# Computing the edge places with a stationary sliding weight window that accumulates all groups in one PSUM bank, then transposing once; helper for pacing the gathers reworked

A Trainium2 kernel in raw Bass, reviewed for correctness before it was run.

## The reference

~~~python
import numpy as np
import jax
import jax.numpy as jnp
def _softmax(x, axis=-1):
    return jax.nn.softmax(x, axis=axis)
def _gelu(x):
    return jax.nn.gelu(x, approximate=True)
def _silu(x):
    return jax.nn.silu(x)
def _sigmoid(x):
    return jax.nn.sigmoid(x)
def _layernorm(x, axis=-1, eps=1e-05):
    m = jnp.mean(x, axis=axis, keepdims=True)
    v = jnp.var(x, axis=axis, keepdims=True)
    return (x - m) / jnp.sqrt(v + eps)
def _scatter_add(tgt, idx, src, axis=0):
    return tgt.at[idx].add(src)
def _segment_sum(src, seg, n):
    return jax.ops.segment_sum(src, seg, n)
kernel_name = 'mk_gnn_resnorm_d2_gnn_r64_44184e'
def setup_inputs(seed: int=0):
    np.random.seed(seed)
    _w = jnp.asarray
    def _rec_inputs():
        import jax
        import jax.numpy as jnp
        _gk = jax.random.key(seed)
        x = -0.000202 + 1 * jax.random.normal(jax.random.fold_in(_gk, 1), (100000, 128), jnp.float32)
        src = jax.random.randint(jax.random.fold_in(_gk, 2), (25000,), 0, 100000, jnp.int32)
        dst = jnp.minimum((100000 * jax.random.uniform(jax.random.fold_in(_gk, 3), (25000,)) ** 2.0).astype(jnp.int32), 99999)
        _o = jnp.argsort(dst, stable=True)
        src = src[_o]
        dst = dst[_o]
        return (x, src, dst)
    x, src, dst = _rec_inputs()
    def _L0_gnn_setup():
        import jax, jax.numpy as jnp
        import numpy as np
        N_NODES = 50000
        N_EDGES = 9375
        D_IN = 128
        D_OUT = 128
        key = jax.random.key(seed)
        k1, k2, k3, k4 = jax.random.split(key, 4)
        x = jax.random.normal(k1, (N_NODES, D_IN), dtype=jnp.float32)
        edge_index = jax.random.randint(k2, (2, N_EDGES), 0, N_NODES, dtype=jnp.int64)
        W1 = jax.random.normal(k3, (2 * D_IN, D_OUT), dtype=jnp.float32) * (1.0 / np.sqrt(2 * D_IN))
        b1 = jnp.zeros((D_OUT,), dtype=jnp.float32)
        W2 = jax.random.normal(k4, (D_OUT, D_OUT), dtype=jnp.float32) * (1.0 / np.sqrt(D_OUT))
        b2 = jnp.zeros((D_OUT,), dtype=jnp.float32)
        return {'x': x, 'edge_index': edge_index, 'W1': W1, 'b1': b1, 'W2': W2, 'b2': b2}
    _L0_gnn_all = _L0_gnn_setup()
    _L0_gnn_in = {k: v for k, v in _L0_gnn_all.items() if k in ('W1', 'b1', 'W2', 'b2')}
    del _L0_gnn_all
    def _L1_gnn_setup():
        import jax, jax.numpy as jnp
        import numpy as np
        N_NODES = 50000
        N_EDGES = 12500
        D_IN = 128
        D_OUT = 128
        key = jax.random.key(seed)
        ks = jax.random.split(key, 8)
        x = jax.random.normal(ks[0], (N_NODES, D_IN), dtype=jnp.float32)
        edge_index = jax.random.randint(ks[1], (2, N_EDGES), 0, N_NODES, dtype=jnp.int64)
        s = 1.0 / np.sqrt(D_IN)
        so = 1.0 / np.sqrt(D_OUT)
        W1 = jax.random.uniform(ks[2], (D_IN, D_OUT), jnp.float32, -s, s)
        b1 = jax.random.uniform(ks[3], (D_OUT,), jnp.float32, -s, s)
        W2 = jax.random.uniform(ks[4], (D_OUT, D_OUT), jnp.float32, -so, so)
        b2 = jax.random.uniform(ks[5], (D_OUT,), jnp.float32, -so, so)
        Wres = jax.random.uniform(ks[6], (D_IN, D_OUT), jnp.float32, -s, s)
        bres = jax.random.uniform(ks[7], (D_OUT,), jnp.float32, -s, s)
        return {'x': x, 'edge_index': edge_index, 'W1': W1, 'b1': b1, 'W2': W2, 'b2': b2, 'Wres': Wres, 'bres': bres}
    _L1_gnn_all = _L1_gnn_setup()
    _L1_gnn_in = {k: v for k, v in _L1_gnn_all.items() if k in ('W1', 'b1', 'W2', 'b2', 'Wres', 'bres')}
    del _L1_gnn_all
    return {'x': x, 'src': src, 'dst': dst, 'L0_gnn_W1': _L0_gnn_in['W1'], 'L0_gnn_b1': _L0_gnn_in['b1'], 'L0_gnn_W2': _L0_gnn_in['W2'], 'L0_gnn_b2': _L0_gnn_in['b2'], 'L1_gnn_W1': _L1_gnn_in['W1'], 'L1_gnn_b1': _L1_gnn_in['b1'], 'L1_gnn_W2': _L1_gnn_in['W2'], 'L1_gnn_b2': _L1_gnn_in['b2'], 'L1_gnn_Wres': _L1_gnn_in['Wres'], 'L1_gnn_bres': _L1_gnn_in['bres']}
def reference(x, src, dst, L0_gnn_W1, L0_gnn_b1, L0_gnn_W2, L0_gnn_b2, L1_gnn_W1, L1_gnn_b1, L1_gnn_W2, L1_gnn_b2, L1_gnn_Wres, L1_gnn_bres):
    import jax
    import jax.numpy as jnp
    def _L0_gnn_ref(x, edge_index, W1, b1, W2, b2):
        import jax, jax.numpy as jnp
        import numpy as np
        N_NODES = 50000
        N_EDGES = 9375
        D_IN = 128
        D_OUT = 128
        row, col = (edge_index[0], edge_index[1])
        x_col = x[col]
        feat = jnp.concatenate([x_col, x[row] - x_col], axis=-1)
        h = jax.nn.relu(feat @ W1 + b1)
        messages = h @ W2 + b2
        out = jax.ops.segment_max(messages, col, num_segments=x.shape[0])
        out = jnp.where(jnp.isneginf(out), jnp.zeros_like(out), out)
        return out
    def _L1_gnn_ref(x, edge_index, W1, b1, W2, b2, Wres, bres):
        import jax, jax.numpy as jnp
        import numpy as np
        N_NODES = 50000
        N_EDGES = 12500
        D_IN = 128
        D_OUT = 128
        src = edge_index[0]
        dst = edge_index[1]
        agg = jax.ops.segment_sum(x[src], dst, num_segments=x.shape[0])
        h = x + agg
        h = jnp.maximum(h @ W1 + b1, 0.0) @ W2 + b2
        res = x @ Wres + bres
        return res + h
    edge_index = jnp.stack([src, dst])
    x = _layernorm(x + _L0_gnn_ref(x, edge_index, L0_gnn_W1, L0_gnn_b1, L0_gnn_W2, L0_gnn_b2), axis=-1)
    x = _layernorm(x + _L1_gnn_ref(x, edge_index, L1_gnn_W1, L1_gnn_b1, L1_gnn_W2, L1_gnn_b2, L1_gnn_Wres, L1_gnn_bres), axis=-1)
    return x
_drawn_inputs = setup_inputs
def setup_inputs(seed=0):
    import zlib
    import numpy as np
    out = dict(_drawn_inputs(seed))
    spreads = {'L0_gnn_b1': (0.0, 0.32), 'L0_gnn_b2': (0.0, 0.1)}
    factors = {'L1_gnn_b1': 3.307}
    for name, (base, spread) in spreads.items():
        noise = np.random.default_rng([zlib.crc32(name.encode()), seed]).standard_normal(out[name].shape)
        drawn = base * np.exp(spread * noise) if base else spread * noise
        out[name] = jnp.asarray(drawn.astype(out[name].dtype))
    for name, factor in factors.items():
        out[name] = (out[name] * factor).astype(out[name].dtype)
    return out
~~~

## The kernel before

This version passed the check below.

Parts that the change does not touch are left out, as marked.

~~~python
from contextlib import ExitStack
import concourse.bass as bass
from concourse import mybir
FP32 = mybir.dt.float32
BF16 = mybir.dt.bfloat16
FP16 = mybir.dt.float16
I32 = mybir.dt.int32
ALU = mybir.AluOpType
ACT = mybir.ActivationFunctionType
AX = mybir.AxisListType
P = 128
EPS = 1e-5
TILES = 4
ROWS = TILES * P
SLOTS = 4
BIG = 1 << 21
LOWEST = -3.0e38
PART = 512
def gnn_program(nc, x, src, dst, e_w1, e_b1, e_w2, e_b2, w1, b1, w2, b2, wres, bres, out):
    N, D = x.shape
    E = src.shape[0]
    UNITS = -(-N // ROWS)
    BODIES = UNITS // SLOTS
    assert UNITS == BODIES * SLOTS and N % 32 == 0
    GROUPS = -(-E // ROWS)
    OF_PARITY = [len(range(q, GROUPS, 2)) for q in range(2)]
    ETILES = GROUPS * TILES
    FULL = E // P
    REST = E - FULL * P
    STEPS = GROUPS + 3
    HEAD = 8
    FIRST_A = HEAD + STEPS
    BORDER = FIRST_A + GROUPS // 2
    FIRST_B = BORDER + SLOTS
    FIRST_C = FIRST_B + STEPS
    SRC_FIRST = GROUPS - 7
    LAST = BODIES - 1
    assert FIRST_C + SLOTS < UNITS and D == P and N <= PART * PART
    ctx = ExitStack()
    with ctx:
        def sb(name, shape, dt=FP32):
            return ctx.enter_context(nc.sbuf_tensor(name, shape, dt))
        def ps(name):
            return ctx.enter_context(nc.psum_tensor(name, [P, ROWS], FP32))
        def sem(name):
            return ctx.enter_context(nc.semaphore(name))
        def sems(name, n):
            return [sem(f"{name}{i}") for i in range(n)]
        x1e_table = nc.dram_tensor("x1e_table", [2 * GROUPS * ROWS, D], FP32, kind="Internal").ap()
        x1eT_spill = nc.dram_tensor("x1eT_spill", [P, GROUPS * ROWS], FP32, kind="Internal").ap()
        src_dram = nc.dram_tensor("src_dram", [ETILES, P], FP32, kind="Internal").ap()
        mask_dram = nc.dram_tensor("mask_dram", [2, ETILES, P], BF16, kind="Internal").ap()
# ... lines 53 to 64 left out
        eps_col = sb("eps_col", [P, 1])
        shared = sb("shared", [P, 6, ROWS])
        index_rows = shared[:, :, :].rearrange("p n d -> p (n d)")[:, 0:20 * P]
        index_rows = index_rows.rearrange("p (a n h e) -> p a n h e", a=2, n=5, h=2)
        idx_in = index_rows[:, 0].bitcast(I32)
# ... lines 70 to 73 left out
        WHOLE = E // ROWS
# ... lines 75 to 86 left out
        junk = sb("junk", [P, 2, ROWS])
        edge_rows = sb("edge_rows", [P, ETILES * P])
        xd_rows = sb("xd_rows", [P, SLOTS, ROWS])
        xsT = sb("xsT", [P, 2, ROWS])
        xdT = sb("xdT", [P, 2, ROWS])
        ehT = sb("ehT", [P, 2, ROWS])
        x1eT = sb("x1eT", [P, 2, ROWS])
        scanT, zT, x1e_rows = shared[:, 0:2, :], shared[:, 2:4, :], shared[:, 4:6, :]
        mask = sb("mask", [P, 2, ROWS], BF16)
        bn_z = sb("bn_z", [P, TILES, 6])
        bn_x = sb("bn_x", [P, 2, TILES, 6])
        mv_e = sb("mv_e", [P, 2, 2 * TILES, 2])
        sd_e = sb("sd_e", [P, 2, 2 * TILES])
        rs_e = sb("rs_e", [P, 2, 2 * TILES])
        zsT_sum = scanT
        sumT = xsT
        eh2T = ehT
        src_bc = sb("src_bc", [P, SLOTS, ROWS])
        steps = shared[:, 2:6, :].bitcast(FP16).rearrange("p n (h d) -> p n h d", h=2)
        match = sb("match", [P, 2, ROWS], FP16)
        deltas = sb("deltas", [P, 2, 2, P], FP16)
        first = sb("first", [P, 2])
        place_w = sb("place_w", [P, 4], FP16)
        row_number = sb("row_number", [P, 1], I32)
        src_value, valid = ehT[:, 0, 0:2 * P], ehT[:, 0, 2 * P:4 * P]
        int_parts = ehT[:, 1, :].bitcast(I32).rearrange("p (a n) -> p a n", a=2)
        parts = x1eT[:, 0, :].rearrange("p (a n) -> p a n", a=2)
        parts_above = x1eT[:, 1, :].rearrange("p (a n) -> p a n", a=2)
        places = shared[:, 0, 0:2 * ETILES].rearrange("p (n c) -> p n c", c=2)
        own_row, to_match = shared[:, 1, 0:ETILES], shared[:, 1, ETILES:2 * ETILES]
        psT = ps("psT")
        psH = ps("psH")
        psY = [ps("psY0"), ps("psY1")]
        psE = [ps(f"psE{i}") for i in range(4)]
        s_w = sem("weights_loaded")
        s_i = sem("indices_loaded")
        s_is = sem("src_indices_loaded")
        s_iz = sem("index_pads_written")
        s_last = sem("last_dst_loaded")
        s_c = sem("constants_built")
        s_turn = sem("scatter_turn")
# ... lines 128 to 132 left out
        s_above = sem("parts_above_loaded")
        s_deltas = sem("deltas_built")
        s_place = sem("places_ready")
        s_rown = sem("row_numbers_written")
        s_paused = sem("pauses_taken")
        s_issued = sem("descriptors_written")
        s_own = sem("own_rows_written")
        src_loaded = sems("src_loaded", SLOTS)
        steps_done = sem("steps_done")
        cand_done = sem("cand_done")
        match_done = sem("match_done")
        pos_done = sem("pos_done")
        places_done = sem("places_done")
        x_loaded = sems("x_loaded", SLOTS)
        stored = sems("stored", SLOTS)
        bn1_done = sem("bn1_done")
        var1_done = sem("var1_done")
        x1_done = sem("x1_done")
        t_done = sem("t_done")
        xT_done = sem("xT_done")
        w1_done = sem("w1_done")
        hT_done = sem("hT_done")
        y_done = sem("y_done")
        var2_done = sem("var2_done")
        std_done = sem("std_done")
        rstd_done = sem("rstd_done")
        o_done = sem("o_done")
        src_gathered = sems("src_gathered", SLOTS)
        dst_gathered = sems("dst_gathered", SLOTS)
        mask_loaded = sems("mask_loaded", 2)
        tx_done = sem("tx_done")
# ... lines 164 to 182 left out
        own_tabled = sems("own_tabled", 2)
        z_gathered = sems("z_gathered", SLOTS)
        maskb_loaded = sems("maskb_loaded", 2)
        x1eT_loaded = sems("x1eT_loaded", 2)
# ... lines 187 to 195 left out
        SRC_IDX_STEP = 2
        WEIGHT_STEPS = SRC_IDX_STEP + 7
        SRC_STEP = WEIGHT_STEPS + 2
        SCAT_STEP = WEIGHT_STEPS + 4
        MASK_STEP = WEIGHT_STEPS + 6
        IDX_STEP = WEIGHT_STEPS + 7
        PARTS_STEP = IDX_STEP + 4
        SETUP_STEPS = PARTS_STEP + 1
        BODY_SHIFT = (SLOTS * ROWS).bit_length() - 1
        assert SLOTS * ROWS == 1 << BODY_SHIFT
        HALF = P * P
        A_ROWS, B_ROWS, Y_ROWS = slice(0, TILES), slice(TILES, 2 * TILES), slice(2 * TILES, 3 * TILES)
# ... lines 208 to 214 left out
        def tiles(ap):
            return ap.rearrange("p (t d) -> p t d", t=TILES)
        def cut(t):
            return slice(t * P, (t + 1) * P)
        def group_rows(g):
# ... lines 220 to 222 left out
        def is_joint(s):
            return 1 <= s <= GROUPS + 1
        def roots_of(n, y=False):
            first = 0 if is_unit(n + 2) else TILES
            last = 3 * TILES if y else 2 * TILES if is_unit(n - 3) else TILES
            return slice(first, last)
        def walk(head, dense, lead_s, step_s, lead_a, step_a, lead_b, step_b, lead_b_early=False):
            for n in range(HEAD):
                head(n)
# ... lines 232 to 249 left out
        def _(sp):
# ... lines 251 to 268 left out
            def store_sources():
                sp.wait_ge(s_dv, SRC_STEP)
                for h in range(2):
                    rows = P if h == 0 else ETILES - P
                    sp.dma_start(src_dram[h * P:h * P + rows, :], src_value[0:rows, cut(h)]).then_inc(s_srcst, 16)
            def store_masks():
                sp.wait_ge(s_dv, MASK_STEP)
# ... lines 276 to 323 left out
            def lead_a():
                sp.wait_ge(match_done, GROUPS)
                sp.wait_ge(s_mst, 64)
                load_mask(0)
# ... lines 328 to 341 left out
            def lead_b():
                for q in range(2):
                    sp.wait_ge(spilled[q], 16 * OF_PARITY[q])
                sp.wait_ge(max_done, GROUPS)
                feed_b(0)
            def step_b(s, n):
                dense(n)
                feed_b(s + 1)
            def load_indices(n, a, done):
                sp.dma_start(idx_in[:, n, 0, :], a[0:HALF].rearrange("(j p) -> j p", p=P)).then_inc(done, 16)
                sp.dma_start(idx_in[0:FULL - P, n, 1, :],
                             a[HALF:FULL * P].rearrange("(j p) -> j p", p=P)).then_inc(done, 16)
                sp.dma_start(idx_in[FULL - P:FULL - P + 1, n, 1, 0:REST],
                             a[FULL * P:E].rearrange("(j p) -> j p", j=1)).then_inc(done, 16)
            sp.wait_ge(s_iz, 1)
            load_indices(0, src, s_is)
# ... lines 358 to 375 left out
            sp.dma_start(last_dst[0:1, :], dst[0:WHOLE * ROWS].rearrange("(o g e) -> o g e", o=1, e=ROWS)[:, :, ROWS - 1],
                         allow_slow_non_contiguous=True).then_inc(s_last, 16)
            walk(head, dense, lead_s, step_s, lead_a, step_a, lead_b, step_b, lead_b_early=True)
            for k in range(SLOTS):
                sp.wait_ge(stored[k], 16 * BODIES)
        @block.gpsimd
        def _(pool):
            nc.gpsimd.memset(idx_in[:, 0, :, :], 0).then_inc(s_iz, 1)
            nc.gpsimd.memset(ident[:, :], 0.0)
            nc.gpsimd.memset(center[:, :], -1.0 / P).then_inc(s_c2, 1)
            nc.gpsimd.memset(idx_in[:, 1, :, :], 0)
            nc.gpsimd.memset(idx_in[:, 2, :, :], BIG)
            nc.gpsimd.memset(idx_in[:, 3:5, :, :], -1).then_inc(s_iz, 1)
            pool.wait_ge(s_c2, 1)
            nc.gpsimd.affine_select(out=ident[:, :], in_=ident[:, :], compare_op=ALU.not_equal, fill=1.0,
                                    base=0, pattern=[[-1, P]], channel_multiplier=1)
            nc.gpsimd.affine_select(out=center[:, :], in_=center[:, :], compare_op=ALU.not_equal, fill=1.0 - 1.0 / P,
                                    base=0, pattern=[[-1, P]], channel_multiplier=1).then_inc(s_c, 1)
            nc.gpsimd.iota(row_number[:, :], pattern=[[0, 1]], base=0, channel_multiplier=1).then_inc(s_rown, 1)
            nc.gpsimd.iota(idx[:, 3, 0:ETILES], pattern=[[P, ETILES]], base=GROUPS * ROWS,
                           channel_multiplier=1).then_inc(s_own, 1)
            pool.wait_ge(s_dv, SRC_IDX_STEP)
            SRC, DST, SCAT, PLACE = range(4)
            issued = [0]
            limit = pool.alloc_register("last_row")
            pool.reg_mov(limit, N - 1)
            def pace(kw):
                issued[0] += 1
                if issued[0] % 2 == 0:
                    kw["engine_sem"] = s_issued
            def issued_pair():
                if issued[0] % 2 == 0:
                    pool.wait_ge(s_issued, issued[0] // 2)
                    pool.nop().then_inc(s_paused, 1)
            def gather(to, table, what, t, done):
                kw = {}
                pace(kw)
                nc.gpsimd.indirect_dma_start(to, None, table, bass.IndirectOffsetOnAxis(idx[:, what, t:t + 1], 0),
                                             **kw).then_inc(done, 16)
                issued_pair()
            def scatter(table, frm, t, done):
                kw = {}
                pace(kw)
                nc.gpsimd.indirect_dma_start(table, bass.IndirectOffsetOnAxis(idx[:, SCAT, t:t + 1], 0), frm, None,
                                             bounds_check=limit, oob_is_err=False, **kw).then_inc(done, 16)
                issued_pair()
            def gather_src(g):
                j, r = divmod(g, SLOTS)
                wait(pool, src_gathered[r], 16 * TILES * j)
                for t in range(TILES):
                    gather(edge_rows[:, cut(g * TILES + t)], x, SRC, g * TILES + t, src_gathered[r])
            def gather_dst(g):
                j, r = divmod(g, SLOTS)
                wait(pool, dst_gathered[r], 16 * TILES * j)
                wait(pool, tx_done, g - SLOTS + 1)
                for t in range(TILES):
                    gather(xd_rows[:, r, cut(t)], x, DST, g * TILES + t, dst_gathered[r])
            for g in range(SRC_FIRST):
                gather_src(g)
                if g == GROUPS // 2:
                    pool.wait_ge(s_dv, IDX_STEP)
                    for d in range(SLOTS):
                        gather_dst(d)
            late = SRC_FIRST
            for g in range(SLOTS, GROUPS):
                gather_dst(g)
                if g % 4 == 0 and late < GROUPS:
                    gather_src(late)
                    late += 1
            assert late == GROUPS
            for q in range(2):
                pool.wait_ge(tabled[q], 16 * OF_PARITY[q])
                pool.wait_ge(own_tabled[q], 16 * OF_PARITY[q])
            pool.wait_ge(s_place, 4)
            for g in range(GROUPS):
                j, r = divmod(g, SLOTS)
                wait(pool, z_gathered[r], 16 * TILES * j)
                for t in range(TILES):
                    gather(edge_rows[:, cut(g * TILES + t)], x1e_table, PLACE, g * TILES + t, z_gathered[r])
            def stores_needed(g):
                top = g + SLOTS - 1
                earlier = pool.value_load(stores_16[0:1, top:top + 1], min_val=0, max_val=16 * LAST)
                return pool.snap(earlier + 16)
            pool.wait_ge(s_dv, SETUP_STEPS)
            count = stores_needed(0)
            for g in range(GROUPS):
                j, r = divmod(g, SLOTS)
                wait(pool, final[r], 16 * TILES * j)
                pool.wait_ge(res_done, g + 1)
                if g < WHOLE and r == 0:
                    for k in range(SLOTS):
                        pool.wait_ge(stored[k], count)
                    pool.nop().then_inc(s_turn, 1)
                elif g == WHOLE:
                    for k in range(SLOTS):
                        pool.wait_ge(stored[k], 16 * BODIES)
                for t in range(TILES):
                    if t == TILES - 1 and r == SLOTS - 1 and g + 1 < WHOLE:
                        count = stores_needed(g + 1)
                    scatter(out, edge_rows[:, cut(g * TILES + t)], g * TILES + t, final[r])
            for r in range(SLOTS):
                pool.wait_ge(final[r], 16 * TILES * len(range(r, GROUPS, SLOTS)))
        @block.vector
        def _(dve):
            v = nc.vector
            step = [0]
            def link(ins):
                step[0] += 1
                ins.then_inc(s_dv, 1)
                dve.wait_ge(s_dv, step[0])
            def stats(bn, rows, done):
                for t in range(TILES):
                    last = v.bn_stats(bn[:, t, :], rows[:, cut(t)])
                last.then_inc(done, 1)
            def center_scale(to, rows, mv, rs, done):
                for t in range(TILES):
                    last = v.tensor_scalar(to[:, cut(t)], rows[:, cut(t)], mv[:, t, 0:1], rs[:, t:t + 1],
                                           ALU.subtract, ALU.mult)
                last.then_inc(done, 1)
            def norm1_stats(n):
                if is_unit(n):
                    dve.wait_ge(x_loaded[n % SLOTS], 16 * (n // SLOTS + 1))
                    stats(bn_a[:, n % 2, :, :], x_in[:, n % SLOTS, :], bn1_done)
            def norm1_var(n):
                if is_unit(n):
# ... lines 501 to 503 left out
                    last.then_inc(var1_done, 1)
            def recip(n, y=False):
                part = roots_of(n, y)
                dve.wait_ge(std_done, n + 3)
# ... lines 508 to 515 left out
            def finish(n):
                if is_unit(n):
# ... lines 518 to 522 left out
                    v.tensor_tensor(tiles(o_rows[:, n % SLOTS, :]), tiles(psY[n % 2][:, :]),
                                    rs[:, slot, B_ROWS].unsqueeze(2).broadcast_to([P, TILES, P]),
                                    ALU.mult).then_inc(o_done, 1)
            def dense(n):
                norm1_scale(n + 1)
# ... lines 528 to 532 left out
            def compare(g):
                if is_group(g):
                    r = g % SLOTS
                    dve.wait_ge(src_loaded[r], 16 * (g // SLOTS + 1))
                    wait(dve, pos_done, g - SLOTS + 1)
                    v.tensor_scalar(steps[:, r, 0, :], src_bc[:, r, :], first[:, 0:1], None, ALU.is_ge)
                    v.tensor_scalar(steps[:, r, 1, :], src_bc[:, r, :], first[:, 1:2], None,
                                    ALU.is_ge).then_inc(steps_done, 1)
            def find(g):
                if is_group(g):
                    q = g % 2
                    dve.wait_ge(cand_done, g + 1)
                    wait(dve, pos_done, g - 1)
                    v.tensor_tensor(match[:, q, :], psE[q][:, :], src_bc[:, g % SLOTS, :],
                                    ALU.is_equal).then_inc(match_done, 1)
            def keep_places(g):
                if is_group(g):
                    dve.wait_ge(pos_done, g + 1)
                    v.tensor_copy(places[:, g * TILES:(g + 1) * TILES, :],
                                  psE[2 + g % 2][:, 0:2 * TILES]
                                  .rearrange("p (n c) -> p n c", c=2)).then_inc(places_done, 1)
            def lead_s():
                dve.wait_ge(s_above, 32)
                v.tensor_tensor(deltas[:, :, :, :].rearrange("p a h j -> p a (h j)"), parts, parts_above,
                                ALU.subtract).then_inc(s_deltas, 1)
            def step_s(s, n):
                compare(s)
                norm1_scale(n + 1)
                find(s - 2)
                norm1_var(n + 2)
                norm1_stats(n + 3)
                recip(n)
                keep_places(s - 3)
            def lead_a():
                dve.wait_ge(places_done, GROUPS)
                dve.wait_ge(s_own, 1)
                v.tensor_copy(own_row, idx[:, 3, 0:ETILES]).then_inc(s_place, 1)
                dve.wait_ge(s_place, 1)
                v.scalar_tensor_tensor(out=to_match, in0=places[:, :, 0], scalar=-float(P), in1=own_row, op0=ALU.add,
                                       op1=ALU.subtract).then_inc(s_place, 1)
                dve.wait_ge(s_place, 2)
                v.tensor_tensor(to_match, to_match, places[:, :, 1], ALU.mult).then_inc(s_place, 1)
                dve.wait_ge(s_place, 3)
                v.tensor_tensor(idx[:, 3, 0:ETILES], to_match, own_row, ALU.add).then_inc(s_place, 1)
            def z_stats(g):
                if is_group(g):
                    dve.wait_ge(bt_done, g + 1)
                    stats(bn_z, psE[3], bnz_done)
            def xs_stats(g, which):
                if is_group(g):
                    if which[0] == 0:
                        dve.wait_ge(src_gathered[g % SLOTS], 16 * TILES * (g // SLOTS + 1))
                    for t in which:
                        last = v.bn_stats(bn_x[:, g % 2, t, :], edge_rows[:, cut(g * TILES + t)])
                    if which[-1] == TILES - 1:
                        last.then_inc(bnx_done, 1)
# ... lines 589 to 615 left out
            def segment_max(g):
                if is_group(g):
# ... lines 618 to 621 left out
                    v.tensor_tensor_scan(scanT[:, q, :], mask[:, q, :], psE[2][:, :],
                                         0.0 if g == 0 else scanT[:, 1 - q, ROWS - 1:ROWS],
                                         ALU.add, ALU.max).then_inc(max_done, 1)
            def residual0(g):
                if is_group(g):
# ... lines 627 to 630 left out
                    v.scalar_tensor_tensor(out=zT[:, q, :], in0=scanT[:, q, :], scalar=bias_cols[:, 1:2],
                                           in1=xdT[:, q, :], op0=ALU.add, op1=ALU.add).then_inc(zT_done, 1)
            def step_a(s, n, h):
                z_stats(s - 2)
# ... lines 635 to 648 left out
            def segment_sum(g):
                if is_group(g):
# ... lines 651 to 654 left out
                    v.tensor_tensor_scan(zsT_sum[:, q, :], mask[:, q, :], psE[0][:, :],
                                         0.0 if g == 0 else zsT_sum[:, 1 - q, ROWS - 1:ROWS],
                                         ALU.mult, ALU.add).then_inc(sum_done, 1)
            def add_dst(g):
                if is_group(g):
# ... lines 660 to 662 left out
                    wait(dve, we_done, g - 1)
                    v.tensor_tensor(sumT[:, q, :], zsT_sum[:, q, :], x1eT[:, q, :], ALU.add).then_inc(hsum_done, 1)
            def lead_b():
                dve.wait_ge(eh_done, GROUPS)
            def step_b(s, n):
                norm1_scale(n + 1)
                norm1_var(n + 2)
                norm1_stats(n + 3)
                segment_sum(s)
                add_dst(s)
                recip(n, is_group(s - 2))
                finish(n - 3)
            v.memset(eps_col[:, :], EPS)
            v.memset(place_w[:, 1:2], 1.0)
            v.memset(place_w[:, 2:3], float(P))
            v.memset(place_w[:, 3:4], 0.0)
            v.memset(parts_above[0:1, :, 0:P], 0.0)
            dve.wait_ge(s_rown, 1)
            v.tensor_copy(place_w[:, 0:1], row_number[:, :])
            dve.wait_ge(s_is, 16 * 3)
            link(v.tensor_copy(idx_f[:, 0, :, :], idx_in[:, 0, :, :]))
            norm1_stats(0)
            norm1_var(0)
            dve.wait_ge(s_pe, 1)
            link(v.tensor_copy(idx[:, 0, :], psE[0][:, 0:2 * P]))
            assert step[0] == SRC_IDX_STEP
            norm1_stats(1)
            recip(-2)
            norm1_var(1)
            norm1_scale(0)
            recip(-1)
            dve.wait_ge(s_w, 16 * 11)
            dve.wait_ge(s_c, 1)
            v.tensor_tensor(wd[:, :], raw[:, W1A, :], raw[:, W1B, :], ALU.subtract)
            link(v.tensor_tensor(wtmp[:, 0, :], raw[:, RES, :], ident[:, :], ALU.add))
            dve.wait_ge(s_pe, 2)
            v.tensor_copy(wc1[:, :], psE[2][:, 0:P])
            link(v.tensor_copy(wtmp[:, 1:3, :], psE[2][:, P:3 * P].rearrange("p (a b) -> p a b", a=2)))
            link(v.tensor_tensor(brow[:, 2, :], brow[:, 0, :], brow[:, 1, :], ALU.add))
            link(v.reduce_sum(bsum[:, 0:1], brow[:, 2, :], axis=AX.X))
            link(v.tensor_scalar(bsum[:, 1:2], bsum[:, 0:1], 1.0 / P, None, ALU.mult))
            link(v.tensor_scalar(brow[:, 2, :], brow[:, 2, :], bsum[:, 1:2], None, ALU.subtract))
            dve.wait_ge(s_pe, 3)
            v.tensor_copy(wc2[:, :], psE[3][:, P:2 * P])
            link(v.scalar_tensor_tensor(out=wcr[:, :], in0=brow[:, 2, :], scalar=1.0 / P, in1=psE[3][:, 0:P],
                                        op0=ALU.mult, op1=ALU.add))
            assert step[0] == WEIGHT_STEPS
            norm1_stats(2)
            def set_sources():
                dve.wait_ge(s_i, 16 * 13)
                link(v.tensor_copy(idx_f[:, 1:5, :, :], idx_in[:, 1:5, :, :]))
                v.tensor_scalar(first[:, :], idx_f[:, 2, :, 0], 1.0 / PART, 1.0, ALU.mult, ALU.add)
                link(v.tensor_scalar(src_value, idx_f[:, 0, :, :].rearrange("p h e -> p (h e)"), 1.0 / PART, 1.0,
                                     ALU.mult, ALU.add))
                assert step[0] == SRC_STEP
            def set_scatters():
                link(v.tensor_tensor(same[:, :, :], idx_f[:, 1, :, :], idx_f[:, 3, :, :], ALU.is_equal))
                link(v.scalar_tensor_tensor(out=idx_f[:, 2, :, :], in0=same[:, :, :], scalar=float(BIG),
                                            in1=idx_f[:, 2, :, :], op0=ALU.mult, op1=ALU.add))
                assert step[0] == SCAT_STEP
            def set_masks():
                link(v.tensor_tensor(same[:, :, :], idx_f[:, 1, :, :], idx_f[:, 4, :, :], ALU.is_equal))
                v.tensor_scalar(mask_rows[:, 0, :, :], same[:, :, :], 1.0, -LOWEST, ALU.subtract, ALU.mult)
                link(v.tensor_copy(mask_rows[:, 1, :, :], same[:, :, :]))
                assert step[0] == MASK_STEP
# ... lines 728 to 762 left out
        def _(act):
# ... lines 764 to 775 left out
            def copy_xT(n):
                if is_unit(n):
                    act.wait_ge(t_done, n + 1)
                    wait(act, y_done, n - 3)
                    a.activation(xT[:, n % SLOTS, :], psT[:, :], ACT.Copy, bias=1.0).then_inc(xT_done, 1)
            def squares(unused, rows, var, done):
                for t in range(TILES):
                    last = a.activation(unused[:, cut(t)], rows[:, cut(t)], ACT.Square, scale=P ** -0.5,
                                        accum_out=var[:, t, 1:2])
                last.then_inc(done, 1)
            def norm2_var(n):
                if is_unit(n):
                    act.wait_ge(y_done, n + 1)
                    squares(junk[:, 0, :], psY[n % 2], mv[:, (n + 3) % SLOTS, B_ROWS, :], var2_done)
            def root(n, y=False):
                part = roots_of(n, y)
                if is_unit(n + 2):
# ... lines 793 to 907 left out
        def _(pe):
            t_ = nc.tensor
            def transpose4(to, rows, done=None):
                for t in range(TILES):
                    last = t_.transpose(to[:, cut(t)], rows[:, cut(t)], ident[:, :])
                if done is not None:
                    last.then_inc(done, 1)
            def product_rows(to, h, xt, done):
                for t in range(TILES):
                    t_.matmul(to[:, cut(t)], h[:, cut(t)], wc2[:, :], start=t == 0, stop=False, skip_group_check=True)
                    last = t_.matmul(to[:, cut(t)], xt[:, cut(t)], wcr[:, :], start=False, stop=t == TILES - 1,
                                     skip_group_check=True)
                last.then_inc(done, 1)
            def first_product(n):
                if is_unit(n):
                    pe.wait_ge(xT_done, n + 1)
                    wait(pe, hT_done, n)
                    t_.matmul(psH[:, :], wc1[:, :], xT[:, n % SLOTS, :], start=True, stop=True).then_inc(w1_done, 1)
            def transposed(n):
                if is_unit(n):
# ... lines 928 to 941 left out
            def transpose_indices():
                pe.wait_ge(s_dv, SCAT_STEP)
                for n in range(2):
                    for h in range(2):
                        last = t_.transpose(psE[1][:, cut(2 * n + h)], idx_f[:, 1 + n, h, :], ident[:, :])
                last.then_inc(s_pe, 1)
            def head(n):
# ... lines 949 to 955 left out
            def candidates(g):
                if is_group(g):
                    q = g % 2
                    pe.wait_ge(steps_done, g + 1)
                    wait(pe, match_done, g - 1)
                    for a in range(2):
                        for h in range(2):
                            last = t_.matmul(psE[q][:, :], deltas[:, a, h, :], steps[:, g % SLOTS, h, :],
                                             start=a + h == 0, stop=a + h == 2)
                    last.then_inc(cand_done, 1)
            def place(g):
                if is_group(g):
                    q, r = g % 2, g % SLOTS
                    pe.wait_ge(match_done, g + 1)
                    wait(pe, places_done, g - 1)
                    for t in range(TILES):
                        to = psE[2 + q][:, 2 * t:2 * t + 2]
                        t_.matmul(to, match[:, q, cut(t)], place_w[:, 0:2], start=True, stop=False,
                                  skip_group_check=True)
                        t_.matmul(to, steps[:, r, 0, cut(t)], place_w[:, 2:4], start=False, stop=False,
                                  skip_group_check=True)
                        last = t_.matmul(to, steps[:, r, 1, cut(t)], place_w[:, 2:4], start=False, stop=True,
                                         skip_group_check=True)
                    last.then_inc(pos_done, 1)
            def step_s(s, n):
                candidates(s - 1)
                first_half(n)
                second_product(n - 2)
                place(s - 2)
            def lead_a():
                pe.wait_ge(match_done, GROUPS)
                pe.wait_ge(places_done, GROUPS)
            def transpose_in(g):
                if is_group(g):
                    r = g % SLOTS
                    pe.wait_ge(src_gathered[r], 16 * TILES * (g // SLOTS + 1))
                    wait(pe, ehT_done, g)
                    transpose4(psE[0], group_rows(g))
                    pe.wait_ge(dst_gathered[r], 16 * TILES * (g // SLOTS + 1))
                    wait(pe, x1eT_done, g - 2)
                    transpose4(psE[1], xd_rows[:, r, :], tx_done)
            def edge_product1(g):
                if is_group(g):
                    q = g % 2
                    pe.wait_ge(xsT_done, g + 1)
                    pe.wait_ge(xdT_done, g + 1)
                    t_.matmul(psE[0][:, :], wd[:, :], xdT[:, q, :], start=True, stop=False)
                    t_.matmul(psE[0][:, :], raw[:, W1B, :], xsT[:, q, :], start=False, stop=True).then_inc(eh_done, 1)
            def edge_product2(g):
                if is_group(g):
                    pe.wait_ge(ehT_done, g + 1)
                    wait(pe, max_done, g)
                    t_.matmul(psE[2][:, :], raw[:, EW2, :], ehT[:, g % 2, :], start=True, stop=True).then_inc(m_done, 1)
            def transpose_z(g):
                if is_group(g):
                    pe.wait_ge(zT_done, g + 1)
                    wait(pe, x1e_done, g)
                    transpose4(psE[3], zT[:, g % 2, :], bt_done)
            def transpose_x1e(s):
                g = s - 2
                if is_group(g):
                    pe.wait_ge(x1e_done, g + 1)
                    pe.wait_ge(xdT_done, min(s + 1, GROUPS))
                    wait(pe, x1eT_done, g)
                    transpose4(psE[1], x1e_rows[:, g % 2, :], xt_done)
            def step_a(s, n, h):
                transpose_in(s)
                edge_product2(s - 1)
                if n is not None and h == 0:
                    first_half(n)
# ... lines 1026 to 1030 left out
            def transpose_src(g):
                if is_group(g):
                    pe.wait_ge(z_gathered[g % SLOTS], 16 * TILES * (g // SLOTS + 1))
                    wait(pe, sum_done, g)
                    transpose4(psE[0], group_rows(g), zt_done)
            def edge_product3(g):
                if is_group(g):
                    q = g % 2
                    pe.wait_ge(hsum_done, g + 1)
                    wait(pe, eh2_done, g)
                    t_.matmul(psE[1][:, :], wc1[:, :], sumT[:, q, :], start=True, stop=True).then_inc(we_done, 1)
            def edge_product4(g):
                if is_group(g):
# ... lines 1044 to 1047 left out
            def lead_b():
                pe.wait_ge(x1eT_done, GROUPS)
                pe.wait_ge(max_done, GROUPS)
            def step_b(s, n):
                first_half(n)
# ... lines 1053 to 1058 left out
            for h in range(2):
                last = t_.transpose(psE[0][:, cut(h)], idx_f[:, 0, h, :], ident[:, :])
            last.then_inc(s_pe, 1)
            transposed(0)
            pe.wait_ge(s_w, 16 * 11)
            pe.wait_ge(s_dv, SRC_IDX_STEP + 1)
            t_.matmul(psE[2][:, 0:P], center[:, :], raw[:, W1R, :], start=True, stop=True)
            t_.matmul(psE[2][:, P:2 * P], wtmp[:, 0, :], center[:, :], start=True, stop=True)
            t_.transpose(psE[2][:, 2 * P:3 * P], raw[:, W2R, :], ident[:, :]).then_inc(s_pe, 1)
            pe.wait_ge(s_dv, SRC_IDX_STEP + 2)
            t_.matmul(psE[3][:, 0:P], wtmp[:, 1, :], center[:, :], start=True, stop=True)
            t_.matmul(psE[3][:, P:2 * P], wtmp[:, 2, :], center[:, :], start=True, stop=True).then_inc(s_pe, 1)
            pe.wait_ge(s_dv, WEIGHT_STEPS)
            walk(head, dense, lead_s, step_s, lead_a, step_a, lead_b, step_b)
_INS = ["x", "src", "dst", "L0_gnn_W1", "L0_gnn_b1", "L0_gnn_W2", "L0_gnn_b2", "L1_gnn_W1", "L1_gnn_b1",
        "L1_gnn_W2", "L1_gnn_b2", "L1_gnn_Wres", "L1_gnn_bres"]
def kernel(**inputs):
# ... lines 1076 to 1080 left out
    for name in _INS:
        a = np.ascontiguousarray(inputs[name])
        arrays[f"in_{name}"] = a
        args.append(nc.dram_tensor(f"in_{name}", a.shape, mybir.dt.from_np(a.dtype), kind="ExternalInput").ap())
    shape = inputs["x"].shape
    args.append(nc.dram_tensor("out_0", shape, FP32, kind="ExternalOutput").ap())
# ... lines 1087 to 1090 left out
~~~

## The change

The place of each edge's match was found with twelve small matmuls per group, with the match and step tiles stationary, and a PSUM copy after every group. The new version keeps a narrow weight table stationary instead. A window slides over the table so that group g writes rows g and GROUPS+g of one bank, and all groups accumulate there with three 512-column matmuls each. After the last group the bank is copied once to SBUF and turned with four transposes, and the index arithmetic reads the turned rows from PSUM. The gather pacing helpers now take their interval as an argument.

~~~diff
--- before.py
+++ after.py
@@ -105,15 +105,15 @@
         steps = shared[:, 2:6, :].bitcast(FP16).rearrange("p n (h d) -> p n h d", h=2)
         match = sb("match", [P, 2, ROWS], FP16)
         deltas = sb("deltas", [P, 2, 2, P], FP16)
         first = sb("first", [P, 2])
-        place_w = sb("place_w", [P, 4], FP16)
+        place_w = sb("place_w", [P, 2, 3 * GROUPS - 1], FP16)
         row_number = sb("row_number", [P, 1], I32)
         src_value, valid = ehT[:, 0, 0:2 * P], ehT[:, 0, 2 * P:4 * P]
         int_parts = ehT[:, 1, :].bitcast(I32).rearrange("p (a n) -> p a n", a=2)
         parts = x1eT[:, 0, :].rearrange("p (a n) -> p a n", a=2)
         parts_above = x1eT[:, 1, :].rearrange("p (a n) -> p a n", a=2)
-        places = shared[:, 0, 0:2 * ETILES].rearrange("p (n c) -> p n c", c=2)
+        place_rows = src_bc[0:2 * GROUPS, 0, :]
         own_row, to_match = shared[:, 1, 0:ETILES], shared[:, 1, ETILES:2 * ETILES]
         psT = ps("psT")
         psH = ps("psH")
         psY = [ps("psY0"), ps("psY1")]
@@ -141,9 +141,10 @@
         steps_done = sem("steps_done")
         cand_done = sem("cand_done")
         match_done = sem("match_done")
         pos_done = sem("pos_done")
-        places_done = sem("places_done")
+        places_kept = sem("places_kept")
+        places_turned = sem("places_turned")
         x_loaded = sems("x_loaded", SLOTS)
         stored = sems("stored", SLOTS)
         bn1_done = sem("bn1_done")
         var1_done = sem("var1_done")
@@ -395,42 +396,43 @@
             nc.gpsimd.iota(idx[:, 3, 0:ETILES], pattern=[[P, ETILES]], base=GROUPS * ROWS,
                            channel_multiplier=1).then_inc(s_own, 1)
             pool.wait_ge(s_dv, SRC_IDX_STEP)
             SRC, DST, SCAT, PLACE = range(4)
-            issued = [0]
+            issued, done_at = [0], [0]
             limit = pool.alloc_register("last_row")
             pool.reg_mov(limit, N - 1)
-            def pace(kw):
+            def pace(kw, every):
                 issued[0] += 1
-                if issued[0] % 2 == 0:
+                if issued[0] % every == 0:
                     kw["engine_sem"] = s_issued
-            def issued_pair():
-                if issued[0] % 2 == 0:
-                    pool.wait_ge(s_issued, issued[0] // 2)
+            def pause(every):
+                if issued[0] % every == 0:
+                    done_at[0] += 1
+                    pool.wait_ge(s_issued, done_at[0])
                     pool.nop().then_inc(s_paused, 1)
-            def gather(to, table, what, t, done):
+            def gather(to, table, what, t, done, every):
                 kw = {}
-                pace(kw)
+                pace(kw, every)
                 nc.gpsimd.indirect_dma_start(to, None, table, bass.IndirectOffsetOnAxis(idx[:, what, t:t + 1], 0),
                                              **kw).then_inc(done, 16)
-                issued_pair()
+                pause(every)
             def scatter(table, frm, t, done):
                 kw = {}
-                pace(kw)
+                pace(kw, 2)
                 nc.gpsimd.indirect_dma_start(table, bass.IndirectOffsetOnAxis(idx[:, SCAT, t:t + 1], 0), frm, None,
                                              bounds_check=limit, oob_is_err=False, **kw).then_inc(done, 16)
-                issued_pair()
+                pause(2)
             def gather_src(g):
                 j, r = divmod(g, SLOTS)
                 wait(pool, src_gathered[r], 16 * TILES * j)
                 for t in range(TILES):
-                    gather(edge_rows[:, cut(g * TILES + t)], x, SRC, g * TILES + t, src_gathered[r])
+                    gather(edge_rows[:, cut(g * TILES + t)], x, SRC, g * TILES + t, src_gathered[r], 2)
             def gather_dst(g):
                 j, r = divmod(g, SLOTS)
                 wait(pool, dst_gathered[r], 16 * TILES * j)
                 wait(pool, tx_done, g - SLOTS + 1)
                 for t in range(TILES):
-                    gather(xd_rows[:, r, cut(t)], x, DST, g * TILES + t, dst_gathered[r])
+                    gather(xd_rows[:, r, cut(t)], x, DST, g * TILES + t, dst_gathered[r], 2)
             for g in range(SRC_FIRST):
                 gather_src(g)
                 if g == GROUPS // 2:
                     pool.wait_ge(s_dv, IDX_STEP)
@@ -450,9 +452,9 @@
             for g in range(GROUPS):
                 j, r = divmod(g, SLOTS)
                 wait(pool, z_gathered[r], 16 * TILES * j)
                 for t in range(TILES):
-                    gather(edge_rows[:, cut(g * TILES + t)], x1e_table, PLACE, g * TILES + t, z_gathered[r])
+                    gather(edge_rows[:, cut(g * TILES + t)], x1e_table, PLACE, g * TILES + t, z_gathered[r], 2)
             def stores_needed(g):
                 top = g + SLOTS - 1
                 earlier = pool.value_load(stores_16[0:1, top:top + 1], min_val=0, max_val=16 * LAST)
                 return pool.snap(earlier + 16)
@@ -544,14 +546,8 @@
                     dve.wait_ge(cand_done, g + 1)
                     wait(dve, pos_done, g - 1)
                     v.tensor_tensor(match[:, q, :], psE[q][:, :], src_bc[:, g % SLOTS, :],
                                     ALU.is_equal).then_inc(match_done, 1)
-            def keep_places(g):
-                if is_group(g):
-                    dve.wait_ge(pos_done, g + 1)
-                    v.tensor_copy(places[:, g * TILES:(g + 1) * TILES, :],
-                                  psE[2 + g % 2][:, 0:2 * TILES]
-                                  .rearrange("p (n c) -> p n c", c=2)).then_inc(places_done, 1)
             def lead_s():
                 dve.wait_ge(s_above, 32)
                 v.tensor_tensor(deltas[:, :, :, :].rearrange("p a h j -> p a (h j)"), parts, parts_above,
                                 ALU.subtract).then_inc(s_deltas, 1)
@@ -561,18 +557,21 @@
                 find(s - 2)
                 norm1_var(n + 2)
                 norm1_stats(n + 3)
                 recip(n)
-                keep_places(s - 3)
             def lead_a():
-                dve.wait_ge(places_done, GROUPS)
+                dve.wait_ge(pos_done, GROUPS)
+                v.tensor_copy(place_rows[:, :], psE[2][0:2 * GROUPS, :]).then_inc(places_kept, 1)
                 dve.wait_ge(s_own, 1)
                 v.tensor_copy(own_row, idx[:, 3, 0:ETILES]).then_inc(s_place, 1)
                 dve.wait_ge(s_place, 1)
-                v.scalar_tensor_tensor(out=to_match, in0=places[:, :, 0], scalar=-float(P), in1=own_row, op0=ALU.add,
-                                       op1=ALU.subtract).then_inc(s_place, 1)
+                dve.wait_ge(places_turned, 1)
+                turned = psE[3][:, 0:TILES * 2 * GROUPS].rearrange("p (t c g) -> p t c g", t=TILES, c=2)
+                by_tile = [a.rearrange("p (g t) -> p t g", t=TILES) for a in (own_row, to_match)]
+                v.scalar_tensor_tensor(out=by_tile[1], in0=turned[:, :, 0, :], scalar=-float(P), in1=by_tile[0],
+                                       op0=ALU.add, op1=ALU.subtract).then_inc(s_place, 1)
                 dve.wait_ge(s_place, 2)
-                v.tensor_tensor(to_match, to_match, places[:, :, 1], ALU.mult).then_inc(s_place, 1)
+                v.tensor_tensor(by_tile[1], by_tile[1], turned[:, :, 1, :], ALU.mult).then_inc(s_place, 1)
                 dve.wait_ge(s_place, 3)
                 v.tensor_tensor(idx[:, 3, 0:ETILES], to_match, own_row, ALU.add).then_inc(s_place, 1)
             def z_stats(g):
                 if is_group(g):
@@ -672,14 +671,14 @@
                 add_dst(s)
                 recip(n, is_group(s - 2))
                 finish(n - 3)
             v.memset(eps_col[:, :], EPS)
-            v.memset(place_w[:, 1:2], 1.0)
-            v.memset(place_w[:, 2:3], float(P))
-            v.memset(place_w[:, 3:4], 0.0)
+            v.memset(place_w[:, :, :], 0.0)
+            v.memset(place_w[:, 0, 2 * GROUPS - 1:2 * GROUPS], 1.0)
+            v.memset(place_w[:, 1, GROUPS - 1:GROUPS], float(P))
             v.memset(parts_above[0:1, :, 0:P], 0.0)
             dve.wait_ge(s_rown, 1)
-            v.tensor_copy(place_w[:, 0:1], row_number[:, :])
+            v.tensor_copy(place_w[:, 0, GROUPS - 1:GROUPS], row_number[:, :])
             dve.wait_ge(s_is, 16 * 3)
             link(v.tensor_copy(idx_f[:, 0, :, :], idx_in[:, 0, :, :]))
             norm1_stats(0)
             norm1_var(0)
@@ -966,26 +965,26 @@
             def place(g):
                 if is_group(g):
                     q, r = g % 2, g % SLOTS
                     pe.wait_ge(match_done, g + 1)
-                    wait(pe, places_done, g - 1)
-                    for t in range(TILES):
-                        to = psE[2 + q][:, 2 * t:2 * t + 2]
-                        t_.matmul(to, match[:, q, cut(t)], place_w[:, 0:2], start=True, stop=False,
-                                  skip_group_check=True)
-                        t_.matmul(to, steps[:, r, 0, cut(t)], place_w[:, 2:4], start=False, stop=False,
-                                  skip_group_check=True)
-                        last = t_.matmul(to, steps[:, r, 1, cut(t)], place_w[:, 2:4], start=False, stop=True,
-                                         skip_group_check=True)
-                    last.then_inc(pos_done, 1)
+                    to = psE[2][0:2 * GROUPS, :]
+                    here = slice(GROUPS - 1 - g, 3 * GROUPS - 1 - g)
+                    t_.matmul(to, place_w[:, 0, here], match[:, q, :], start=g == 0, stop=False, skip_group_check=True)
+                    t_.matmul(to, place_w[:, 1, here], steps[:, r, 0, :], start=False, stop=False, skip_group_check=True)
+                    t_.matmul(to, place_w[:, 1, here], steps[:, r, 1, :], start=False, stop=g == GROUPS - 1,
+                              skip_group_check=True).then_inc(pos_done, 1)
             def step_s(s, n):
                 candidates(s - 1)
                 first_half(n)
                 second_product(n - 2)
                 place(s - 2)
             def lead_a():
                 pe.wait_ge(match_done, GROUPS)
-                pe.wait_ge(places_done, GROUPS)
+                pe.wait_ge(places_kept, 1)
+                w = 2 * GROUPS
+                for t in range(TILES):
+                    last = t_.transpose(psE[3][:, t * w:(t + 1) * w], place_rows[:, cut(t)], ident[0:w, 0:w])
+                last.then_inc(places_turned, 1)
             def transpose_in(g):
                 if is_group(g):
                     r = g % SLOTS
                     pe.wait_ge(src_gathered[r], 16 * TILES * (g // SLOTS + 1))
@@ -1009,8 +1008,10 @@
             def transpose_z(g):
                 if is_group(g):
                     pe.wait_ge(zT_done, g + 1)
                     wait(pe, x1e_done, g)
+                    if g == 0:
+                        pe.wait_ge(s_place, 3)
                     transpose4(psE[3], zT[:, g % 2, :], bt_done)
             def transpose_x1e(s):
                 g = s - 2
                 if is_group(g):
~~~

## The check

The check is the build for the chip, then a run in the instruction-level simulator with its race detector on. The run must end, and the outputs must be finite and agree with the reference within bounds. The ways it can end:

A. it passes
B. a data race: two accesses to the same memory (SBUF, PSUM or DRAM) that nothing orders, a PSUM bank conflict among them
C. a semaphore race: a wait that different increments can meet, or an increment or clear that is not ordered with a wait and can change what the wait sees
D. deadlock or hang: instructions wait on each other for ever, whether the build finds the cycle, the simulator stops, or the run times out
E. NaN or inf turns up in an output or on the way
F. wrong values: finite, but they differ from the reference by more than the check allows
G. a read of memory that was never written or still holds another tile's data, or an access out of bounds
H. the build refuses the kernel: no space, an operand or instruction that the hardware rules do not allow, or a check of the builder such as low-precision accumulation
I. the chip stops the program with an error

## The review, before the run

Sizes: E = 25000 gives GROUPS = 49, ETILES = 196 and 2*GROUPS = 98. `place_w` is [128, 2, 146] in FP16.

**Window.** `here = slice(GROUPS - 1 - g, 3 * GROUPS - 1 - g)` is 48..146 for g = 0 and 0..98 for g = 48, so it stays inside the table. Column 48 lands on output row g and column 97 on row 49+g. Row g receives row number + 128·(steps 0 + steps 1), and row 49+g receives the match count. These are the old two columns. The other rows receive exact zeros, because `match` and `steps` are fully written and the rest of the table is memset to 0.

**PSUM psE[2].** The output [98, 512] fp32 fills one bank. Only `start=g == 0` clears the written bits, over all four quadrants, and the other 146 matmuls add. No other visible code writes psE[2] in this phase: candidates use psE[0..1] and dense work uses psT, psH and psY. The setup readers finish before `pe.wait_ge(s_dv, WEIGHT_STEPS)`. The next writer, `edge_product2(0)`, follows `pe.wait_ge(places_kept, 1)`.

**Removed back-pressure.** `places_done` guarded the old psE[2+q] tiles and, in DVE's `lead_a`, the reads of the old `places`. `match` reuse still waits on `pos_done` g-1. `steps` and `src_bc` reuse keep their waits. `pos_done` rises once per group to 49, which is what `dve.wait_ge(pos_done, GROUPS)` needs.

**place_rows over src_bc slot 0.** Group 48 is the last user of slot 0. Its load is awaited in `compare(48)`. Its last read, `find(48)`, precedes match_done 49, then place(48), then pos_done 49. No later load targets the slot.

**psE[3].** Four transposes of [98, 128] with `ident[0:w, 0:w]` give [128, 98] each, 392 columns in total. The column is t·98 + c·49 + g, which matches "p (t c g)". `by_tile` maps g·4+t to (t, g). Each DVE operation has one PSUM input. `transpose_z(0)` waits for s_place 3, after the second and last PSUM read.

**Handshake.** DVE copies, then raises places_kept. PE transposes, then raises places_turned. DVE then continues. Before its lead_a, PE needs only work that DVE issued in step_s, so no cycle appears in the code shown. The s_place counts remain 1, 2, 3, 4.

**Pacing.** Every call passes 2, so `done_at` equals the old `issued // 2`.

**Numerics.** FP16 holds 0..128 exactly. Places stay near 25000 in fp32, which is exact. The fp32 transposes move values unchanged.

**Space.** `place_w` grows from 8 to 584 bytes per partition. The visible buffers come to about 155 KB of roughly 208 KiB. The allocations not shown make this likely to fit but not certain. The net semaphore change is +1.

**Least trusted place.** `v.memset(place_w[:, :, :], 0.0)` is followed, with no wait on DVE's own completion, by two memsets and a `tensor_copy` into columns of the same table. The old writes were disjoint. This is write-after-write on one engine. The Trainium skill's VectorE page says the next operation does not start until the pipe empties, and its measured same-engine hazard is a read after a write, which does not occur here. PE reads the table only after match_done 1, many DVE instructions later. The final bytes are therefore right. The remaining doubt is whether the race detector demands a semaphore for same-engine overwrites. The kernel's self-waits, such as `dve.wait_ge(s_place, 2)`, guard reads of fresh results. PE's accumulating matmuls already overwrite unsynchronised, so such an order is accepted at least there.

Chances: A 0.60, B 0.22, C 0.01, D 0.03, E 0.01, F 0.03, G 0.02, H 0.07, I 0.01.

Forecast: A

## The result

The version failed with a data race.

~~~text
RaceCondition: Single-core race (core 0)
WRITE(place_w) without proper synchronization with prior op WRITE(place_w) which is DVE instruction #2, but this WRITE is only synchronized with DVE instructions through #0.
Prior Instruction I-4796 : DVE Memset out=[dt.uint32@place_w_set:[[146, 128], [1, 146]]] mode=Const constant=0 
Current Instruction I-4797 : DVE Memset out=[dt.float16@place_w_set+97:[[292, 128], [1, 1]]] mode=Const constant=15360 
~~~

## The repair

A later version passed the same check. Against the failing version:

~~~diff
--- before.py
+++ after.py
@@ -136,18 +136,19 @@
         s_rown = sem("row_numbers_written")
         s_paused = sem("pauses_taken")
         s_issued = sem("descriptors_written")
         s_own = sem("own_rows_written")
         src_loaded = sems("src_loaded", SLOTS)
         steps_done = sem("steps_done")
         cand_done = sem("cand_done")
         match_done = sem("match_done")
         pos_done = sem("pos_done")
+        place_cleared = sem("place_weights_cleared")
         places_kept = sem("places_kept")
         places_turned = sem("places_turned")
         x_loaded = sems("x_loaded", SLOTS)
         stored = sems("stored", SLOTS)
         bn1_done = sem("bn1_done")
         var1_done = sem("var1_done")
         x1_done = sem("x1_done")
         t_done = sem("t_done")
         xT_done = sem("xT_done")
@@ -666,19 +667,20 @@
             def step_b(s, n):
                 norm1_scale(n + 1)
                 norm1_var(n + 2)
                 norm1_stats(n + 3)
                 segment_sum(s)
                 add_dst(s)
                 recip(n, is_group(s - 2))
                 finish(n - 3)
             v.memset(eps_col[:, :], EPS)
-            v.memset(place_w[:, :, :], 0.0)
+            v.memset(place_w[:, :, :], 0.0).then_inc(place_cleared, 1)
+            dve.wait_ge(place_cleared, 1)
             v.memset(place_w[:, 0, 2 * GROUPS - 1:2 * GROUPS], 1.0)
             v.memset(place_w[:, 1, GROUPS - 1:GROUPS], float(P))
             v.memset(parts_above[0:1, :, 0:P], 0.0)
             dve.wait_ge(s_rown, 1)
             v.tensor_copy(place_w[:, 0, GROUPS - 1:GROUPS], row_number[:, :])
             dve.wait_ge(s_is, 16 * 3)
             link(v.tensor_copy(idx_f[:, 0, :, :], idx_in[:, 0, :, :]))
             norm1_stats(0)
             norm1_var(0)
~~~

## Which parts matter

Each of these was run through the same check:

- only the part of the repair at lines 145 to 145 (from `places_kept = sem("places_kept")`) of the failing version: failed with a data race, as before

## Why

The vector stream now prepares the weight table in two layers:

`v.memset(place_w[:, :, :], 0.0)`
`v.memset(place_w[:, 0, 2 * GROUPS - 1:2 * GROUPS], 1.0)`

The first line writes every element of `place_w`. The second rewrites one column of it. Nothing between them waits for the first to complete, so two writes to the same bytes stand unordered.

The message matches these lines number by number. With E = 25000 and 512 rows per group, GROUPS is 49 and `place_w` is [128, 2, 146] in FP16. That is 292 halves, or 146 words per partition.

The prior instruction is a constant-0 memset of 146 uint32 words in 128 partitions, which is the full clear. The current one writes one FP16 element at +97, and 2 * GROUPS - 1 = 97. Its constant 15360 is 0x3C00, which is FP16 1.0.

The checker says the current write is synchronised with DVE instructions only through #0, while the clear is DVE instruction #2. Being issued later on the same engine therefore did not count as ordering for this pair.

The kernel before the change had the same style of code without an overlap. Its memsets wrote columns 1, 2 and 3, and its `tensor_copy` wrote column 0, so every element was written once. The sliding window needs zeros around the three weight columns (two in half 0, one in half 1), and the blanket clear that supplies them created the overlap.

Two more writes follow the clear into the same table: `v.memset(place_w[:, 1, GROUPS - 1:GROUPS], float(P))` and `v.tensor_copy(place_w[:, 0, GROUPS - 1:GROUPS], row_number[:, :])`. Both go to column 48 of their half, which the clear also wrote. The wait before the copy, `dve.wait_ge(s_rown, 1)`, counts a Pool increment and says nothing about the DVE clear. The run stopped at the first pair, so whether these two would be reported is not shown.

The working part of the repair is the increment on the clear and the wait behind it:

`v.memset(place_w[:, :, :], 0.0).then_inc(place_cleared, 1)`
`dve.wait_ge(place_cleared, 1)`

The increment fires when the clear completes, and the wait holds the DVE queue until then. One wait covers all three later writes, since they follow it in the same stream. This adds a real order and does not merely hide the pair from the checker.

The declaration `place_cleared = sem("place_weights_cleared")` is needed as a name but orders nothing. Run alone, it failed with a data race as before. The increment and the wait were not run apart from each other. By the code, an increment that nobody waits for orders nothing, and a wait without the increment would never be met (both not run).

Since the repaired version passes, the rest of the change is not at fault under this check: the window, the single accumulation bank, the four transposes, the reuse of `src_bc` and the pacing arguments.

## On a chip

Not settled. The Trainium skill's VectorE page says that the gap between vector operations is not a data-visibility fence and that an operation that is not held may start earlier, but the harm it measures is a stale read after a write, and nothing shown measures one write overtaking another on the same engine. If the clear did land last, by the code a weight column would become zero and the places would be wrong.

## The review in hindsight

The review named the right line as its least trusted place and described the overlap correctly, then forecast A with 0.22 on B.

One step that went too far was the conclusion "The final bytes are therefore right." It rested on the page's words that the next operation does not start until the pipe empties, and on the measured hazard being a read after a write. Neither proves that two overlapping writes are ordered. The same page says the gap is not a visibility fence and that an operation that is not held starts earlier.

The second was the use made of a sentence that the review itself limited to PE: "PE's accumulating matmuls already overwrite unsynchronised, so such an order is accepted at least there." Accumulation on the tensor engine says nothing about plain DVE writes. The check asks whether something orders the two accesses. The vector stream has no completion wait between the clear and the column memset.

The review also observed "The old writes were disjoint." That meant the earlier pass gave no precedent for this pair, which was a reason to give B more weight. The window arithmetic, the reuse of `src_bc` and the handshake were traced correctly, as the repaired version's pass bears out.

## What to carry to other kernels

When a buffer changes from being written piece by piece to being cleared whole and then patched, look for a completion wait between the clear and the first patch, even if one engine does both. This race detector did not accept issue order on the vector engine as ordering for two overlapping writes. Compare the byte ranges of consecutive writes: the disjoint column writes passed, and the overlapping ones passed once the clear had an increment and the stream waited on it. A semaphore that is only declared does not order them, nor does a wait on another engine's increment that does not itself follow the clear's completion.
